# A change to a kernel

A Trainium2 kernel in raw Bass. Each change is traced through the code before it is run; then its result is given, and at the end why.

## The inputs

The reference program's inputs, by name, type and shape:

~~~text
x: float32 [3125, 256]
src: int32 [53125]
dst: int32 [53125]
edge_attr_3: float32 [53125, 3]
L0_gnn_W: float32 [256, 256]
L0_gnn_a_src: float32 [8, 32]
L0_gnn_a_dst: float32 [8, 32]
L0_gnn_edge_W: float32 [256, 3]
L0_gnn_edge_b: float32 [256]
L0_gnn_bias: float32 [256]
L1_gnn_W1l: float32 [256, 256]
L1_gnn_b1l: float32 [256]
L1_gnn_W1r: float32 [256, 256]
L1_gnn_W2l: float32 [256, 256]
L1_gnn_b2l: float32 [256]
L1_gnn_W2r: float32 [256, 256]
L1_gnn_W3l: float32 [256, 256]
L1_gnn_b3l: float32 [256]
L1_gnn_W3r: float32 [256, 256]
L2_gnn_W: float32 [256, 256]
L2_gnn_b: float32 [256]
L3_gnn_W0: float32 [256, 256]
L3_gnn_al0: float32 [4, 64]
L3_gnn_ar0: float32 [4, 64]
L3_gnn_b0: float32 [256]
L3_gnn_W1: float32 [256, 256]
L3_gnn_al1: float32 [4, 64]
L3_gnn_ar1: float32 [4, 64]
L3_gnn_b1: float32 [256]
~~~

## The kernel

This version passes the check below. Parts that the changes do not touch are left out, as marked.

~~~python
import concourse.bass as bass
from concourse import mybir
from contextlib import ExitStack
F32 = mybir.dt.float32
I32 = mybir.dt.int32
BF16 = mybir.dt.bfloat16
F16 = mybir.dt.float16
ALU = mybir.AluOpType
ACT = mybir.ActivationFunctionType
AX = mybir.AxisListType
N, E, D = 3125, 53125, 256
P = 128
FC = D // P
TILES = -(-E // P)
# ... lines 15 to 17 left out
CW = 4 * P
CHUNKS = [(0, P)] + [(lo, CW) for lo in range(P, NPAD, CW)]
NCH = len(CHUNKS)
# ... lines 21 to 23 left out
BIG = 1.0e30
EPS = 1e-5
TW = D + 16
T = 8
NG = TILES // T
SLOTS = T + 1
LINKS = T + 2
# ... lines 31 to 33 left out
ATT = [l for l in range(NL) if LAYERS[l][0] != "sum"]
# ... lines 35 to 44 left out
STORES = [[0, 0]]
for _c in range(NCH * (NL + 1)):
# ... lines 47 to 53 stand in the diff
TABLES_ASIDE = 16 * 4
ASIDE = 16 * 3 * 4
SUM_BUFS = 4
PENS = 3 * P + 1
TQ = TILES // 4
PARTS = 3
LANDED_BEFORE = {l: 16 * T * NG // SUM_BUFS * ATT.index(l) for l in ATT}
PACK = 4
PACKS = TILES // PACK
# ... lines 63 to 65 left out
NCK = -(-PACKS // CP)
CC = 448
WIDTHS = [CC] * (NCK - 1) + [200]
FULL = CP * (NCK - 1)
# ... lines 70 to 73 left out
NQ = ROWS // HQ
# ... lines 75 to 83 left out
def gnn_program(nc, a, out, stop):
    last_stage = NL - 1 if stop is None else stop
    ctx = ExitStack()
    with ctx:
        def sb(name, shape, dt=F32):
            return ctx.enter_context(nc.sbuf_tensor(name, shape, dt))
# ... lines 90 to 102 left out
        bias = sb("bias", [P, 7, FC])
        w_enc = sb("w_enc", [4 * PARTS * PARTS, D], BF16)
        ident = sb("ident", [P, P])
# ... lines 106 to 111 left out
        one = sb("one", [1, 1])
        head_of = {8: sb("head_of8", [8, FC, P]), 4: sb("head_of4", [4, FC, P])}
# ... lines 114 to 139 left out
        high_row = high_rows.rearrange("p (h e) -> p h e", h=2)
        near = sb("near", [P, 2, T, 4 * PARTS], BF16)
# ... lines 142 to 152 stand in the diff
        edge_hot = [low[:, b * T * P:(b + 1) * T * P].rearrange("p (t n) -> p t n", t=T) for b in range(2)]
        edge_sums = low[:, 2 * T * P:2 * T * P + 2 * (9 + D)].rearrange("p (b d) -> p b d", b=2)
# ... lines 155 to 188 left out
        al = sb("al", [P, 64])
        al3 = sb("al3", [P, 64])
# ... lines 191 to 204 stand in the diff
        other_f = sb("other_f", [4, FC])
        part = [rows[:, i * FC * CW:(i + 1) * FC * CW].rearrange("p (f n) -> p f n", f=FC) for i in range(4)]
# ... lines 207 to 211 left out
        def tb(w, b):
            at = 4 * FC * CW + CW + b * 4 * w
            return rows[:, at:at + 4 * w].rearrange("p (k w) -> p k w", k=4)
# ... lines 215 to 219 left out
        pens_of_tile = rT[0:TQ, 1, 640:640 + 4 * PENS].rearrange("p (j w) -> p j w", j=4)
        ps = ctx.enter_context(nc.psum_tensor("ps", [P, 8, 512], F32))
# ... lines 222 to 226 left out
        more_ps = ps[:, 6:8, 0:SPAN]
        alT_ps = ps[0:64, 5, 0:P]
# ... lines 229 to 235 stand in the diff
        gat_ex_ps = [ps[:, 1, b * 4 * T:(b + 1) * 4 * T].rearrange("p (t h) -> p t h", t=T) for b in range(2)]
        gat_max_ps = ps[0:32, 1, 128:256]
# ... lines 238 to 247 left out
        pen_ends = nc.dram_tensor("pen_ends", (2, TILES), F32, kind="Internal").ap()
        adjacency = nc.dram_tensor("adjacency", (NCK * P, ROWS * CC), F16, kind="Internal").ap()
        inverse_degrees = nc.dram_tensor("inverse_degrees", (1, NPAD), F32, kind="Internal").ap()
        pen_rows = nc.dram_tensor("pen_rows", (TILES, PENS), F32, kind="Internal").ap()
# ... lines 252 to 263 left out
        seg_landed = [sem("seg_landed0"), sem("seg_landed1")]
# ... lines 265 to 295 left out
        rescaled = sem("rescaled")
        al_ready = sem("al_ready")
        alT_ready = sem("alT_ready")
        scans_ready = sem("scans_ready")
        last_ready = sem("last_ready")
        carry_ready = sem("carry_ready")
        carryT_ready = sem("carryT_ready")
        shift_ready = sem("shift_ready")
        back_ready = sem("back_ready")
        ex_ready = sem("ex_ready")
        resc_ready = sem("resc_ready")
        resc_copied = sem("resc_copied")
        dve_step = sem("dve_step")
# ... lines 309 to 347 left out
        class Steps:
# ... lines 349 to 356 left out
            def done(self, ins):
                self.k += 1
                ins.then_inc(self.s, 1)
                return self.base + self.i * self.per + self.k
            def wait(self, at):
                self.eng.wait_ge(self.s, at)
            def then(self, ins):
                self.wait(self.done(ins))
# ... lines 365 to 368 left out
        def wait_alone(eng, s, value):
            eng.wait_ge(s, value)
            eng.sem_inc(passed, 1)
# ... lines 372 to 424 left out
        def src_rows(l, par):
            W = LAYERS[l][2]
            at = par * T * TW
            return rows[:, at:at + T * W].rearrange("p (t w) -> p t w", t=T)
# ... lines 429 to 451 left out
        def tables_landed(eng, l, par, h):
            if l == 0:
                eng.wait_ge(seg_landed[par], SEG_LOADS[l] * (h + 1))
            else:
                eng.wait_ge(gat_seg_landed[par], SEG_LOADS[l] * (NG // SEGS * (l - 5) + h + 1))
# ... lines 457 to 460 left out
        def edge_pe(pe, l, turns, sum_turns):
# ... lines 462 to 468 stand in the diff
            def encode(m, j, h, q):
# ... lines 470 to 474 left out
                for i in range(2):
                    k = 2 * q + i
                    ins = mm(enc_ps[:, i, :], attr[:, par, k * P:(k + 1) * P], w_enc[:, :], start=True, stop=True)
                ins.then_inc(enc_ready, 1)
            def spread(m, j, h, q):
# ... lines 480 to 485 left out
                for i in range(2):
                    k = 2 * q + i
                    ins = mm(ps[:, i, 0:TW], edge_turned[:, par, k, :], spans[:, k, :], start=True, stop=True)
                ins.then_inc(h_ready, 1)
            def turn_scores(n):
                if not (isinstance(n, int) and n == 0):
# ... lines 492 to 516 stand in the diff
                             start=k == 0, stop=k == T - 1)
                return ins
# ... lines 519 to 523 left out
            def turned(par):
                for f in range(FC):
                    nc.tensor.transpose(gat_ps[par][:, f * P:(f + 1) * P], edge_sums[:, par, f * P:(f + 1) * P], ident[:, :])
                return nc.tensor.transpose(edge_den_ps[par], edge_sums[:, par, D:D + 9], ident[:, :])
# ... lines 528 to 541 left out
            def step(g, h, j):
                n = None if is_last(g) else g + 1
                m = None if n is None or is_last(n) else n + 1
                of_m = (m, *next_group(j, h, 2))
                if m is not None:
# ... lines 547 to 550 left out
                if n is not None:
                    turn_scores(n)
# ... lines 553 to 565 stand in the diff
                    spread(*of_m, 3)
                if n is not None:
                    turn_back(n)
                turn_sums(g, j)
                if n is not None:
# ... lines 571 to 575 left out
            spread(1, 1, 0, 0)
            encode(1, 1, 0, 1)
# ... lines 578 to 587 stand in the diff
            gat_loop(pe, step)
        def adjacency_pe(pe):
            mm = nc.tensor.matmul
            pe.wait_ge(row_out, ROWS)
            for j in range(PACKS):
                if j >= 4:
                    pe.wait_ge(adj_copied, 2 * (j - 3))
                for k in range(PACK):
# ... lines 596 to 600 left out
                    for h, (at, end) in enumerate(HALVES):
                        ins = mm(adj_ps[j % 4][:, h, 0:(end - at) * SPAN], lo, hot[:, at * SPAN:end * SPAN],
                                 start=k == 0, stop=k == PACK - 1 and j % CP == 0)
                    ins.then_inc(key_used, 1)
                if j % CP > 0:
                    shared = pe.value_load(place[0:1, j:j + 1], min_val=0, max_val=CC)
                    pe.wait_ge(adj_copied, 2 * j)
                    for h, (at, end) in enumerate(HALVES):
                        of_row = adj_ps[j % 4][:, h, 0:(end - at) * SPAN].rearrange("p (t n) -> p t n", n=SPAN)
                        ins = mm(of_row[:, :, 0:1], ident16[:, :], adj_stage[j // CP % 2][:, at:end, bass.ds(shared, 1)],
# ... lines 611 to 613 left out
        def sum_pe(pe, l, turns, sum_turns):
            mm = nc.tensor.matmul
# ... lines 616 to 649 left out
        def gat_pe(pe, l, turns, sum_turns):
            mm = nc.tensor.matmul
            H = 4
            TH = T * H
# ... lines 654 to 663 left out
            def turn_scores(n):
                wait_alone(pe, al_ready, ag + n + 1)
                nc.tensor.transpose(alT_ps[0:TH, :], al3[:, 0:TH], ident[:, :]).then_inc(alT_ready, 1)
            def turn_back(n):
                wait_alone(pe, shift_ready, ag + n + 1)
                nc.tensor.transpose(back_ps[:, 0:TH], shifted[0:TH, :], ident[0:TH, 0:TH]).then_inc(back_ready, 1)
            def rescales(n, par):
                if not (isinstance(n, int) and n == 0):
                    pe.wait_ge(rescaled, ag + n)
                wait_alone(pe, ex_ready, ag + n + 1)
                mm(gat_resc_ps, head_any[:, :], resc_by_f[par][:, :], start=True, stop=True).then_inc(resc_ready, 1)
# ... lines 675 to 729 left out
        def node_pe(pe, s):
            mm = nc.tensor.matmul
# ... lines 732 to 778 left out
            def spread_rstd(i):
                n = CHUNKS[i][1]
                pe.wait_ge(diag_ready, lb + i + 1)
                mm(ps[:, 2, 0:n], mean_w[:, :], diag[:, 0:n], start=True, stop=True).then_inc(rstd_ready, 1)
# ... lines 783 to 834 left out
        def edge_act(act, l):
            H = 8
            TH = T * H
            def hot(g, par, half):
# ... lines 839 to 845 left out
                for k in range(4 * half, 4 * half + 4):
                    ins = nc.scalar.activation(edge_hot[par][:, k, :], iota[:, 0:P], ACT.Abs, scale=-1.0,
                                               bias=local[:, bass.ds(g * T + k, 1)])
                if half == 1:
                    ins.then_inc(hot_step, 1)
                    act.wait_ge(hot_step, g + 1)
                    nc.scalar.activation(edge_hot[par], edge_hot[par], ACT.Relu, scale=-1.0, bias=unit[:, :]).then_inc(onehot_ready, 1)
            def encoded(m, q):
                at = 4 * m + q
                act.wait_ge(enc_ready, at + 1)
                if not (isinstance(at, int) and at < 2):
                    act.wait_ge(prod_ready, at - 1)
                nc.scalar.activation(enc[:, q % 2, :, :].rearrange("p t (h d) -> p t h d", h=H)[:, :, :, 1:HEAD],
# ... lines 859 to 869 stand in the diff
            def node_sums_out(g, j):
# ... lines 871 to 874 left out
            def step(g, h, j):
                n = None if is_last(g) else g + 1
                m = None if n is None or is_last(n) else n + 1
                b = (j + 1) % SUM_BUFS
                if m is not None:
                    encoded(m, 0)
                    encoded(m, 1)
                if n is not None:
                    hot(n, b % 2, 0)
                if m is not None:
                    encoded(m, 2)
                if n is not None:
                    hot(n, b % 2, 1)
                if m is not None:
                    encoded(m, 3)
                node_sums_out(g, j)
                if n is not None:
# ... lines 892 to 894 left out
            nc.scalar.activation(enc.rearrange("p b t (h d) -> p (b t h) d", h=H)[:, :, 0:1], unit[:, :].unsqueeze(2).broadcast_to([P, 4 * H, 1]), ACT.Copy)
# ... lines 896 to 904 left out
        def gat_act(act, l):
            H = 4
            TH = T * H
            ag, gl = NG * ATT.index(l), NG * (l - 5)
            def hot(g, par):
                act.wait_ge(windows_done, ag + g - 1)
                for k in range(T):
                    ins = nc.scalar.activation(gat_hot[par][:, k, :], iota[:, 0:P], ACT.Abs, scale=-1.0,
                                               bias=local[:, bass.ds(g * T + k, 1)])
                ins.then_inc(hot_step, 1)
                act.wait_ge(hot_step, ag + g + 1)
                nc.scalar.activation(gat_hot[par], gat_hot[par], ACT.Relu, scale=-1.0, bias=unit[:, :]).then_inc(onehot_ready, 1)
            def weights(n, b):
                act.wait_ge(shift_ready, ag + n + 1)
# ... lines 919 to 923 left out
                nc.scalar.activation(src_rows(l, b)[:, :, D:D + H], exponents, ACT.Exp).then_inc(ex_ready, 1)
# ... lines 925 to 973 left out
        def node_act(act, s):
# ... lines 975 to 985 left out
            def stds(i):
                nk = CHUNKS[i][1] // P
                act.wait_ge(var_ready, lb + i + 1)
                nc.scalar.activation(std[:, i % 2, 0:nk], ps[:, 2, 0:nk], ACT.Sqrt, bias=eps[:, :]).then_inc(std_ready, 1)
# ... lines 990 to 1002 left out
            def roots_out(i):
                lo, n = CHUNKS[i]
                if s in ROOT_STAGES and not last:
                    act.wait_ge(root_ready, NCH * ROOT_STAGES.index(s) + i + 1)
                    for f in range(FC):
                        if s < 3:
                            ins = nc.scalar.activation(acc[:, f, lo:lo + n], ps[:, 4 + f, 0:n], ACT.Identity,
                                                       bias=bias[:, s + 1, f:f + 1])
# ... lines 1011 to 1041 left out
                    rows_out(i, 1)
        def edge_dve(dve, l, ch, turns, sum_turns):
# ... lines 1044 to 1050 stand in the diff
                par, turn = pair_of(j, h)
                dve.wait_ge(high_landed[par], 16 * (turn + 1))
                V.tensor_scalar(edge_turned[:, par, :, :].rearrange("p t e -> p (t e)"), high_row[:, par, :], rank[:, 0:1],
                                None, ALU.is_equal).then_inc(edge_turned_ready, 1)
            def products(m, q):
                at = 4 * m + q
                dve.wait_ge(enc_copied, at + 1)
                dve.wait_ge(h_ready, at + 1)
                V.tensor_tensor(prod[:, q % 2, :, :], enc[:, q % 2, :, :], h_ps[:, :, H:TW], ALU.mult).then_inc(prod_ready, 1)
            def reductions(m, q):
                if q == 0 and not (isinstance(m, int) and m == 0):
                    dve.wait_ge(al_ready, m)
                dve.wait_ge(prod_ready, 4 * m + q + 1)
                V.tensor_reduce(grid(al)[:, 2 * q:2 * q + 2, :], prod[:, q % 2, :, :].rearrange("p t (h d) -> p t h d", h=H),
                                AX.X, ALU.add).then_inc(reduced, 1)
# ... lines 1066 to 1073 stand in the diff
                dve.wait_ge(alT_ready, n + 1)
                aT, pn = alT_ps[0:TH, :], pens[0:TH, par, 0:P + 1]
                V.tensor_tensor_scan(fwd[0:TH, :], pn[:, 0:P], aT, -BIG, ALU.add, ALU.max)
# ... lines 1077 to 1102 stand in the diff
                    dve.wait_ge(ex_ready, g + 1)
                x = src_rows(l, b)[:, 4 * half:4 * half + 4, :]
                z = x[:, :, H:TW].rearrange("p t (h d) -> p t h d", h=H)[:, :, :, 1:HEAD]
                V.tensor_tensor(z, z, x[:, :, 0:H].unsqueeze(3).broadcast_to([P, 4, H, D // H]), ALU.mult).then_inc(msg_ready, 1)
            def rescale_node(g, par):
                node = V.value_load(base[0:1, bass.ds(g, 1)], min_val=0, max_val=N)
                if isinstance(g, int) and g == 0:
                    dve.wait_ge(acc_cleared, 1)
# ... lines 1111 to 1119 stand in the diff
                win = acc[:, :, bass.ds(node, P)]
                return V.tensor_tensor(win, win, gat_ps[par].rearrange("p (f n) -> p f n", f=FC), ALU.add)
            def add_group(g, par):
                node = V.value_load(base[0:1, bass.ds(g, 1)], min_val=0, max_val=N)
                dve.wait_ge(added, g + 1)
                dve.wait_ge(rescaled, g + 1)
# ... lines 1126 to 1146 left out
            def step(g, h, j):
                n = None if is_last(g) else g + 1
                m = None if n is None or is_last(n) else n + 1
                of_n, of_x = next_group(j, h, 1), next_group(j, h, 3)
                messages(g, j, 0)
                if m is not None and not is_last(m):
# ... lines 1153 to 1155 left out
                if m is not None:
                    products(m, 0)
                if n is not None:
                    edge_scores(n, *of_n)
                messages(g, j, 1)
                if m is not None:
                    reductions(m, 0)
                if n is not None:
                    scans(n, *of_n)
# ... lines 1165 to 1188 stand in the diff
                reductions(0, q)
            turned_hots(1, 1, 0)
            turned_hots(2, 2, 0)
            products(1, 0)
            edge_scores(0, 0, 0)
# ... lines 1194 to 1203 stand in the diff
            ch.flat()
            gat_loop(dve, step, ch, EDGE_STEPS)
            add_group(NG - 1, 1)
        def adjacency_dve(dve):
            V = nc.vector
            def lo_hots(b):
                if b > 1:
                    dve.wait_ge(key_used, LO_TILES * (b - 1))
                V.tensor_tensor(lo_hot[b % 2], iota16[:, 0:P].unsqueeze(1).broadcast_to([P, LO_TILES, P]),
                                lo_of[:, b * LO_TILES:(b + 1) * LO_TILES].unsqueeze(2).broadcast_to([P, LO_TILES, P]),
# ... lines 1214 to 1221 left out
        def sum_dve(dve, l, turns, sum_turns, more_turns):
# ... lines 1223 to 1227 left out
            for c in range(NCK):
# ... lines 1229 to 1234 left out
                if mean:
                    V.tensor_tensor(weighed[c % 2][:, :, 0:width], summed,
                                    norm[:, bass.ds(node, width)].unsqueeze(1).broadcast_to([P, FC, width]), ALU.mult).then_inc(window_weighed, 1)
# ... lines 1238 to 1242 left out
            def window(w):
                steps = [0]
                def then(ins):
                    steps[0] += 1
                    ins.then_inc(more_step, 1)
                    dve.wait_ge(more_step, more_turns.now() * MORE_STEPS + steps[0])
# ... lines 1249 to 1268 left out
                V.tensor_tensor(more_lo_hot, iota16[:, 0:P].unsqueeze(1).broadcast_to([P, PACK, P]),
                                lo_of[:, bass.ds(j * PACK, PACK)].unsqueeze(2).broadcast_to([P, PACK, P]), ALU.is_equal).then_inc(more_ready, 1)
                at = V.value_load(at_of[0:1, :], min_val=0, max_val=N)
# ... lines 1272 to 1278 left out
                if mean:
                    then(V.tensor_tensor(more_weighed, more_ps, norm[:, bass.ds(at, SPAN)].unsqueeze(1).broadcast_to([P, FC, SPAN]), ALU.mult))
# ... lines 1281 to 1289 left out
        def gat_dve(dve, l, ch, turns, sum_turns):
            V = nc.vector
            H = 4
            TH = T * H
            HL = H * LINKS
            ag, gl = NG * ATT.index(l), NG * (l - 5)
            node_reg = dve.alloc_register(f"node{l}")
            grid = lambda x: x[:, 0:TH].rearrange("p (t h) -> p t h", h=H)
# ... lines 1298 to 1301 left out
            def edge_scores(n, b, h):
                dve.wait_ge(er_ready, gl + n + 1)
                ch.then(V.tensor_reduce(grid(al), er_ps.rearrange("p t k h -> p t h k"), AX.X, ALU.add))
                rows_landed(dve, l, b, h)
                ch.then(V.tensor_tensor(grid(al), grid(al), src_rows(l, b)[:, :, D:D + H], ALU.add))
                V.scalar_tensor_tensor(al3[:, 0:TH], al[:, 0:TH], 0.2, al[:, 0:TH], ALU.mult, ALU.max).then_inc(al_ready, 1)
            def scans(n, j):
                dve.wait_ge(alT_ready, ag + n + 1)
                aT, pn = alT_ps[0:TH, :], gat_pens[j][0:TH, 0:P + 1]
                V.tensor_tensor_scan(fwd[0:TH, :], pn[:, 0:P], aT, -BIG, ALU.add, ALU.max)
                V.tensor_tensor_scan(bwd[0:TH, ::-1], pn[:, 1:P + 1][:, ::-1], aT[:, ::-1], -BIG, ALU.add,
# ... lines 1313 to 1332 stand in the diff
                dve.sem_inc(seg_free, 1)
            def messages(g, b, half):
                if half == 0:
                    dve.wait_ge(ex_ready, ag + g + 1)
                x = src_rows(l, b)[:, 4 * half:4 * half + 4, :]
                V.tensor_tensor(x[:, :, 0:D].rearrange("p t (h d) -> p t h d", h=H), x[:, :, 0:D].rearrange("p t (h d) -> p t h d", h=H),
                                gat_ex_ps[b % 2][:, 4 * half:4 * half + 4, :].unsqueeze(3).broadcast_to([P, 4, H, D // H]), ALU.mult).then_inc(msg_ready, 1)
            def rescale_node(g, par):
                node = V.value_load(base[0:1, bass.ds(g, 1)], min_val=0, max_val=N)
                dve.wait_ge(resc_ready, ag + g + 1)
                dve.wait_ge(added, ag + g + 1)
                col = acc[:, :, bass.ds(node, 1)]
                V.tensor_tensor(col, col, gat_resc_ps.unsqueeze(2), ALU.mult)
                dcol = den[0:H, bass.ds(node, 1)]
                V.tensor_tensor(dcol, dcol, resc_h[par][0:H, :], ALU.mult).then_inc(rescaled, 1)
# ... lines 1348 to 1352 left out
            def add_group(g, par):
                node = V.value_load(base[0:1, bass.ds(g, 1)], min_val=0, max_val=N)
                dve.wait_ge(added, ag + g + 1)
                dve.wait_ge(rescaled, ag + g + 1)
# ... lines 1357 to 1375 left out
            def step(g, h, j):
# ... lines 1377 to 1388 left out
                if n is not None:
                    carried_at = carry(n, b)
# ... lines 1391 to 1403 left out
        def node_dve(dve, s, ch):
# ... lines 1405 to 1424 left out
            def inputs(i):
# ... lines 1426 to 1446 left out
                else:
                    V.tensor_tensor(x, acc[:, :, lo:lo + n], both(norm[:, lo:lo + n]), ALU.mult).then_inc(to_act, 1)
# ... lines 1449 to 1460 left out
            def centred(i):
# ... lines 1462 to 1464 left out
                V.tensor_tensor(x, x, both(ps[:, 3, 0:n]), ALU.subtract).then_inc(c_ready, 1)
            def diagonals(i):
# ... lines 1467 to 1470 left out
                V.scalar_tensor_tensor(diag[:, 0:n].rearrange("p (k n) -> p k n", k=nk),
                                       ident[:, :].unsqueeze(1).broadcast_to([P, nk, P]), float(D),
                                       std[:, i % 2, 4:4 + nk].unsqueeze(2).broadcast_to([P, nk, P]),
                                       ALU.mult, ALU.mult).then_inc(diag_ready, 1)
# ... lines 1475 to 1526 left out
        def _(sp):
# ... lines 1528 to 1561 left out
            sp.dma_start(pen_rows.rearrange("(p j) w -> p j w", j=4), pens_of_tile).then_inc(tables_aside, 16)
            for j in range(2):
                sp.dma_start(pen_ends[j:j + 1, :].rearrange("o (p k) -> (o p) k", k=4), ends_of_tile[:, j, :]).then_inc(tables_aside, 16)
            sp.wait_ge(attr_split, 1)
            for k in range(PARTS):
                for j in range(PARTS):
                    at = 4 * (PARTS * k + j)
                    sp.dma_start(attr_parts[at:at + 4, :].rearrange("c (b n) -> (c b) n", n=ATTR), attr_part[:, k, :]).then_inc(aside, 16)
# ... lines 1570 to 1586 left out
            def load_adjacency(l):
                for c in range(NCK):
                    for q in range(NQ):
                        at = NQ * c + q
                        if c > 0:
                            sp.wait_ge(piece_used, NQ * NCK * (l - 1) + at - NQ + 1)
# ... lines 1593 to 1601 left out
            def edge_tables(x, h, par):
# ... lines 1603 to 1618 left out
                        node = sp.value_load(tile_base[0:1, bass.ds(x * T + k, 1)], min_val=0, max_val=NPAD - P)
                        sp.dma_start(spans[:, k, :], tables[0][bass.ds(node, P), :]).then_inc(span_landed[q], 16)
# ... lines 1621 to 1633 stand in the diff
                kind, H, _ = LAYERS[l]
                def seg(g, j, l=l, H=H):
                    done = NG * ATT.index(l) + 2
                    sp.wait_ge(seg_free, done if isinstance(g, int) else done - SEGS + g + 1)
                    sp.dma_start(gat_high[j], in_tiles[bass.ds(g, 1), :].partition_broadcast(P)).then_inc(gat_seg_landed[j], 16)
                    sp.dma_start(gat_pens[j][0:T * H, :],
                                 pen_rows[bass.ds(g * T, T), :].unsqueeze(1).broadcast_to([T, H, PENS])).then_inc(gat_seg_landed[j], 16)
                    sp.dma_start(gat_pen_row[:, j, :, 1:T + 1],
                                 pen_ends[:, bass.ds(g * T, T)].unsqueeze(1).broadcast_to([2, H, T])).then_inc(gat_seg_landed[j], 16)
# ... lines 1643 to 1663 left out
        def _(pool):
            one_left = Steps(pool, consts)
            one_left.then(nc.gpsimd.memset(ident[:, :], 0.0))
# ... lines 1667 to 1693 left out
            def split_rows(l):
                for i, (lo, n) in enumerate(CHUNKS):
                    nk, b, at = n // P, (NCH * l + i) % 2, lo // P
                    wait_alone(pool, row_out, ROWS * l + at + nk)
# ... lines 1698 to 1702 left out
                    nc.gpsimd.tensor_tensor(to[2], x, to[1], ALU.subtract).then_inc(parts_ready, 1)
# ... lines 1704 to 1746 left out
        def _(pe):
            mm = nc.tensor.matmul
# ... lines 1749 to 1787 left out
        def _(dve):
# ... lines 1789 to 1828 left out
            ends = ((slice(0, FULL), slice(0, NCK - 1), CC), (slice(FULL, PACKS), slice(NCK - 1, NCK), WIDTHS[-1]))
            for of, at, width in ends:
                first, out_of = pack[:, of].rearrange("p (c i) -> p c i", c=at.stop - at.start), more_upto[:, of].rearrange("p (c i) -> p c i", c=at.stop - at.start)
                ch.then(V.tensor_scalar(chunk_node[:, at].unsqueeze(2), first[:, :, 0:1], NPAD - width, None, ALU.min))
                ch.then(V.tensor_tensor(out_of, first, chunk_node[:, at].unsqueeze(2).broadcast_to(list(first.shape)), ALU.subtract))
                ch.then(V.tensor_scalar(unfit[:, of], more_upto[:, of], float(width - SPAN), None, ALU.is_gt))
                ch.then(V.scalar_tensor_tensor(more_upto[:, of], unfit[:, of], 2.0 * NPAD, more_upto[:, of], ALU.mult, ALU.add))
                ch.then(V.tensor_scalar(place[0:1, of], more_upto[0:1, of], float(width), None, ALU.min))
            ch.then(V.scalar_tensor_tensor(by_pack(key), unfit[:, :].unsqueeze(2).broadcast_to([P, PACKS, PACK]), float(KEYS), by_pack(key), ALU.mult, ALU.add))
            dve.sem_inc(keys_ready, 1)
            ch.then(V.tensor_tensor(more_upto[:, :], last_of_pack[:, :], pack[:, :], ALU.subtract))
            ch.then(V.tensor_scalar(whole, more_upto[:, :], 1.0 / SPAN, None, ALU.mult))
            ch.then(V.tensor_copy(more_before[:, :], whole))
            ch.then(V.scalar_tensor_tensor(more_upto[:, :], more_before[:, :], -float(SPAN), more_upto[:, :], ALU.mult, ALU.add))
            for low_end in (0.0, float(SPAN)):
                ch.then(V.scalar_tensor_tensor(more_before[:, :], more_upto[:, :], low_end, more_before[:, :], ALU.is_ge, ALU.add))
            ch.then(V.tensor_scalar(more_before[:, :], more_before[:, :], 1.0, None, ALU.subtract))
            ch.then(V.tensor_tensor(more_before[:, :], more_before[:, :], unfit[:, :], ALU.add))
            ch.then(V.tensor_tensor_scan(more_upto[:, :], more_before[:, :], more_before[:, :], 0.0, ALU.add, ALU.max))
            ch.then(V.tensor_tensor(more_before[:, :], more_upto[:, :], more_before[:, :], ALU.subtract))
# ... lines 1849 to 1851 left out
            ch.then(V.tensor_scalar(first_of_tile.unsqueeze(2), of_tile(dst_by_group)[:, :, 0:1], NPAD - P, None, ALU.min))
            V.tensor_tensor(of_tile(in_tile), of_tile(dst_by_group), first_of_tile.unsqueeze(2).broadcast_to([NG, T, P]), ALU.subtract)
            V.tensor_scalar(tile_at[:, :].unsqueeze(2), seg_of_tile[:, :, 1:2], NPAD - P, 4 * PARTS, ALU.min, ALU.mult)
            V.tensor_scalar(tile_base[:, :], dst_idx[0:1, :], NPAD - P, None, ALU.min)
            for at, x, y in ((0, slice(1, P + 2), slice(0, P + 1)), (P + 1, slice(1, P + 1), slice(0, 1)),
                             (2 * P + 1, slice(1, P + 1), slice(P + 1, P + 2))):
                a, b = seg_of_tile[:, :, x], seg_of_tile[:, :, y]
                ins = V.tensor_tensor(pens_of_tile[:, :, at:at + a.shape[2]], a, b.broadcast_to(list(a.shape)), ALU.not_equal)
            for j, (x, y) in enumerate(((P, 0), (P + 1, 1))):
                ins = V.tensor_tensor(ends_of_tile[:, j, :], seg_of_tile[:, :, x], seg_of_tile[:, :, y], ALU.not_equal)
            V.tensor_tensor(head_any[:, :], head_of[4][:, 0, :], head_of[4][:, 1, :], ALU.add)
# ... lines 1863 to 1876 stand in the diff
            for n in (1, 2):
# ... lines 1878 to 1884 left out
            for l in range(n_edge_layers):
# ... lines 1886 to 1889 left out
                    gat_dve(dve, l, ch, turns, sum_turns)
# ... lines 1891 to 1897 stand in the diff
       + ["dst_groups", "dst_seg", "last_row", "pack_row", "last_pack_row"])
# ... lines 1899 to 1949 left out
~~~

## The check

Each version is built for the chip and then run in the instruction-level simulator with its race detector on. The run must end, and the outputs must be finite and agree with the reference within bounds. A version can fail by a data race, a semaphore race, a deadlock, NaN or inf, wrong values, a read of memory that it has not written, or a refusal by the build. The simulator fills memory that was never written with NaN and refuses most reads of bytes that still belong to an earlier tile.

## Change 1, to the kernel above

~~~diff
--- before.py
+++ after.py
@@ -47,7 +47,7 @@
     _l = _c // NCH
     _in_hbm = 0 if _l in SUMS else 32 if _l in (5, 6) else 16
     STORES.append([v + _in_hbm * (b == _c % 2) for b, v in enumerate(STORES[-1])])
-SEG_LOADS = {0: 48, 5: 48, 6: 48}
+SEG_LOADS = {0: 64, 5: 48, 6: 48}
 SEGS = 4
 ATTR = 4 * PAD_E // P
 HEAD = D // 8 + 1
@@ -142,11 +142,14 @@
         split = sb("split", [P, 2, 4, 4 * PARTS], BF16)
         left = sb("left", [P, 2, 4, 4])
         gat_pen_row = sb("gat_pen_row", [2, SEGS, 4, LINKS])
-        edge_pen_row = sb("edge_pen_row", [1, 4 * 8 * SLOTS])
-        ends_row = sb("ends_row", [32, 4, LINKS])
-        linked = sb("linked", [32, 2 * (4 * LINKS + 2)])
-        carry_of = sb("carry_of", [32, 2 * 32])
-        edge_perm = sb("edge_perm", [65, 2, 8, SLOTS])
+        edge_pen_row = sb("edge_pen_row", [64, 2, 4, LINKS])
+        ends_row = sb("ends_row", [64, 4, LINKS])
+        linked = sb("linked", [64, 2 * (4 * LINKS + 2)])
+        carry_of = sb("carry_of", [64, 2 * 32])
+        head_at8 = sb("head_at8", [64, P])
+        head_sel8 = sb("head_sel8", [64, P])
+        other8 = sb("other8", [64, FC + 1])
+        resc8 = [sb(f"resc8{p}", [64, FC + 1]) for p in range(2)]
         tile_base = sb("tile_base", [1, TILES], I32)
         edge_turned = attr_all.rearrange("p (b t e) -> p b t e", b=2, t=T)
         low = rT[:, :, :].rearrange("p f n -> p (f n)")
@@ -191,14 +194,12 @@
         pens = sb("pens", [64, 2, PENS])
         gat_pens = [pens[:, 0, :], pens[:, 1, :]] + [w_table[1 + j][0:64, :, :].rearrange("p f d -> p (f d)")[:, 0:PENS] for j in range(2)]
         gat_high = [high_row[:, 0, :], high_row[:, 1, :]] + [w_table[3 + j][:, :, :].rearrange("p f d -> p (f d)").bitcast(BF16) for j in range(2)]
-        walks = sb("walks", [65, 2 * P])
+        walks = sb("walks", [64, 2 * P])
         fwd, bwd = walks[:, 0:P], walks[:, P:2 * P]
         segmax = sb("segmax", [64, P])
         shifted = sb("shifted", [64, P])
-        carry_row = sb("carry_row", [1, 2 * (8 * SLOTS + 1)])
-        carry_th = sb("carry_th", [1, 2, 64])
-        rescale = sb("rescale", [8, 1])
-        resc_f = [sb(f"resc_f{p}", [P, FC]) for p in range(2)]
+        rescale = sb("rescale", [64, 1])
+        resc_f = [sb(f"resc_f{p}", [P, FC + 1]) for p in range(2)]
         resc_h = [sb(f"resc_h{p}", [8, 1]) for p in range(2)]
         resc_by_f = [sb(f"resc_by_f{p}", [4, FC]) for p in range(2)]
         head_any = sb("head_any", [4, P])
@@ -229,7 +230,7 @@
         carry_ps = ps[0:64, 5, P:P + 2]
         edge_ps = ps[0:1, 5, 132:276]
         back_ps = ps[:, 5, 320:384]
-        resc_ps = ps[:, 5, 384:384 + FC]
+        resc_ps = ps[:, 5, 384:384 + FC + 1]
         er_ps = ps[:, 4, 0:4 * PARTS * T].rearrange("p (t k h) -> p t k h", t=T, k=PARTS)
         near_ps = [ps[:, 3 * b:3 * b + 3, 0:4 * TQ].rearrange("p c (w q) -> p c w q", w=4) for b in range(2)]
         gat_resc_ps = ps[:, 0, 0:FC]
@@ -462,7 +463,6 @@
             mm = nc.tensor.matmul
             H = 8
             TH = T * H
-            HS = H * SLOTS
             pe.wait_ge(row_out, ROWS * (l + 1))
             pe.wait_ge(tables_aside, TABLES_ASIDE)
             pe.wait_ge(aside, ASIDE + 16)
@@ -492,25 +492,13 @@
                     pe.wait_ge(resc_copied, n)
                 wait_alone(pe, al_ready, n + 1)
                 nc.tensor.transpose(alT_ps[0:TH, :], al3[:, 0:TH], ident[:, :]).then_inc(alT_ready, 1)
-            def edges(n):
-                wait_alone(pe, scans_ready, n + 1)
-                for j, ends in ((0, fwd[0:TH + 1, P - 1:P]), (1, bwd[0:TH + 1, 0:1])):
-                    ins = mm(edge_ps[:, j * HS:(j + 1) * HS], ends, edge_perm[:, j, :, :].rearrange("p h s -> p (h s)"),
-                             start=True, stop=True)
-                ins.then_inc(last_ready, 1)
-            def carries(n):
-                wait_alone(pe, carry_ready, n + 1)
-                for j in range(2):
-                    ins = mm(carry_ps[0:TH, j:j + 1], carry_th[:, j, 0:TH], one[:, :], start=True, stop=True)
-                ins.then_inc(carryT_ready, 1)
             def turn_back(n):
                 wait_alone(pe, shift_ready, n + 1)
                 nc.tensor.transpose(back_ps[:, 0:TH], shifted[0:TH, :], ident[0:TH, 0:TH]).then_inc(back_ready, 1)
             def rescales(n, b):
                 wait_alone(pe, ex_ready, n + 1)
-                for f in range(FC):
-                    ins = mm(resc_ps[:, f:f + 1], head_of[H][:, f, :], resc_h[b % 2][0:H, :], start=True, stop=True)
-                ins.then_inc(resc_ready, 1)
+                mm(resc_ps[:, 0:FC], head_at8[:, :], resc8[b % 2][:, 0:FC], start=True, stop=True)
+                mm(resc_ps[:, FC:FC + 1], head_sel8[:, :], resc8[b % 2][:, FC:FC + 1], start=True, stop=True).then_inc(resc_ready, 1)
             def sum_tiles(par, b, ks):
                 for k in ks:
                     ins = mm(edge_node_ps[par], edge_hot[par][:, k, :], src_rows(l, b)[:, k, 0:TW],
@@ -553,13 +541,9 @@
                 if m is not None:
                     spread(*of_m, 1)
                     encode(*of_m, 2)
-                if n is not None:
-                    edges(n)
                 if m is not None:
                     spread(*of_m, 2)
                     encode(*of_m, 3)
-                if n is not None:
-                    carries(n)
                 sums(g, j, 1, range(4, 6))
                 sum_tiles(j % 2, j, range(6, 8)).then_inc(node_ready, 1)
                 if m is not None:
@@ -578,10 +562,8 @@
             turn_scores(0)
             spread(1, 1, 0, 1)
             encode(1, 1, 0, 2)
-            edges(0)
             spread(1, 1, 0, 2)
             encode(1, 1, 0, 3)
-            carries(0)
             spread(1, 1, 0, 3)
             turn_back(0)
             rescales(0, 0)
@@ -859,11 +841,11 @@
                                      enc_ps.rearrange("p t (h d) -> p t h d", h=H), ACT.Relu).then_inc(enc_copied, 1)
             def weights(n, b):
                 act.wait_ge(shift_ready, n + 1)
-                nc.scalar.activation(resc_h[b % 2][0:H, :], rescale[0:H, :], ACT.Exp)
+                nc.scalar.activation(resc8[b % 2][:, :], other8[:, :], ACT.Exp, bias=rescale[:, :])
                 nc.scalar.activation(src_rows(l, b)[:, :, H:H + 1], unit[:, :].unsqueeze(2).broadcast_to([P, T, 1]), ACT.Copy)
                 act.wait_ge(back_ready, n + 1)
-                nc.scalar.activation(src_rows(l, b)[:, :, 0:H], back_ps[:, 0:TH].rearrange("p (t h) -> p t h", h=H),
-                                     ACT.Exp).then_inc(ex_ready, 1)
+                nc.scalar.activation(src_rows(l, b)[:, :, 0:H].rearrange("p t (b h) -> p t b h", b=2),
+                                     back_ps[:, 0:TH].rearrange("p (b t h) -> p t b h", b=2, t=T), ACT.Exp).then_inc(ex_ready, 1)
             def rescales(n, b):
                 act.wait_ge(resc_ready, n + 1)
                 nc.scalar.activation(resc_f[b % 2][:, :], resc_ps, ACT.Copy).then_inc(resc_copied, 1)
@@ -1044,7 +1026,7 @@
             V = nc.vector
             H = 8
             TH = T * H
-            HS = H * SLOTS
+            HL = 4 * LINKS
             node_reg = dve.alloc_register(f"node{l}")
             grid = lambda x: x[:, 0:TH].rearrange("p (t h) -> p t h", h=H)
             def turned_hots(x, j, h):
@@ -1066,8 +1048,9 @@
             def edge_scores(n, b, h):
                 dve.wait_ge(reduced, 4 * n + 4)
                 rows_landed(dve, l, b, h)
-                ch.then(V.tensor_tensor(grid(al), grid(al), src_rows(l, b)[:, :, 0:H], ALU.add))
-                V.scalar_tensor_tensor(al3[:, 0:TH], al[:, 0:TH], 0.2, al[:, 0:TH], ALU.mult, ALU.max).then_inc(al_ready, 1)
+                ch.then(V.tensor_tensor(al3[:, 0:TH].rearrange("p (b t h) -> p t b h", b=2, t=T), al[:, 0:TH].rearrange("p (t b h) -> p t b h", b=2, t=T),
+                                        src_rows(l, b)[:, :, 0:H].rearrange("p t (b h) -> p t b h", b=2), ALU.add))
+                V.scalar_tensor_tensor(al3[:, 0:TH], al3[:, 0:TH], 0.2, al3[:, 0:TH], ALU.mult, ALU.max).then_inc(al_ready, 1)
             def scans(n, j, h):
                 par, turn = pair_of(j, h)
                 tables_landed(dve, l, par, turn)
@@ -1077,26 +1060,23 @@
                 V.tensor_tensor_scan(bwd[0:TH, ::-1], pn[:, 1:P + 1][:, ::-1], aT[:, ::-1], -BIG, ALU.add,
                                      ALU.max).then_inc(scans_ready, 1)
             def carry(n, par):
-                dve.wait_ge(last_ready, n + 1)
-                pr = edge_pen_row[0:1, par * 2 * HS:(par + 1) * 2 * HS]
-                V.tensor_tensor_scan(carry_row[0:1, 0:HS], pr[:, 0:HS], edge_ps[:, 0:HS], -BIG, ALU.add, ALU.max)
-                ch.then(V.tensor_tensor_scan(carry_row[0:1, HS:2 * HS][:, ::-1], pr[:, HS:2 * HS][:, ::-1],
-                                             edge_ps[:, HS:2 * HS][:, ::-1], -BIG, ALU.add, ALU.max))
-                V.tensor_copy(edge_perm[TH:TH + 1, 0, :, 0:1],
-                              carry_row[0:1, 0:HS].rearrange("o (h s) -> o h s", h=H)[:, :, T:SLOTS])
-                into = carry_row[0:1, 0:2 * (HS + 1)].rearrange("o (j x) -> o j x", j=2)[:, :, 0:HS]
-                V.tensor_copy(carry_th[:, :, 0:TH].rearrange("o j (t h) -> o j h t", h=H),
-                              into.rearrange("o j (h s) -> o j h s", h=H)[:, :, :, 0:T]).then_inc(carry_ready, 1)
-            def maxima(n, par):
                 dve.wait_ge(scans_ready, n + 1)
+                ch.done(V.transpose(ends_row.rearrange("p h s -> p s h")[:, 1:T + 1, :], walks[0:TH, P - 1:P + 31]))
                 ch.then(V.tensor_tensor(segmax[0:TH, :], fwd[0:TH, :], bwd[0:TH, :], ALU.max))
-                dve.wait_ge(carryT_ready, n + 1)
+                pr = edge_pen_row[0:34, par, :, :].rearrange("p h s -> p (h s)")
+                ends = ends_row[0:34, :, :].rearrange("p h s -> p (h s)")
+                V.tensor_tensor_scan(linked[0:34, 0:HL], pr, ends, -BIG, ALU.add, ALU.max)
+                ch.then(V.tensor_tensor_scan(linked[0:34, HL:2 * HL][:, ::-1], pr[:, ::-1], ends[:, ::-1], -BIG, ALU.add, ALU.max))
+                V.tensor_copy(ends_row[0:34, :, 0:1], linked[0:34, 0:HL].rearrange("p (h s) -> p h s", h=4)[:, :, T:T + 1])
+                into = linked[:, :].rearrange("p (j x) -> p j x", j=2)[:, :, 0:HL].rearrange("p j (h s) -> p j s h", h=4)
+                return ch.done(V.transpose(carry_of[:, :].rearrange("p (j t h) -> p j t h", j=2, h=4), into[:, :, 0:T, :]))
+            def maxima(n, par, carried_at):
+                ch.wait(carried_at)
                 for j in range(2):
                     ch.then(V.scalar_tensor_tensor(segmax[0:TH, :], pens[0:TH, par, P + 1 + j * P:2 * P + 1 + j * P],
-                                                   carry_ps[0:TH, j:j + 1], segmax[0:TH, :], ALU.add, ALU.max))
+                                                   carry_of[:, 33 * j:33 * j + 1], segmax[0:TH, :], ALU.add, ALU.max))
                 V.tensor_tensor(shifted[0:TH, :], alT_ps[0:TH, :], segmax[0:TH, :], ALU.subtract)
-                V.tensor_scalar(rescale[0:H, :], carry_ps[0:H, 0:1], segmax[0:H, 0:1], 0.0, ALU.subtract,
-                                ALU.min).then_inc(shift_ready, 1)
+                V.tensor_scalar(rescale[:, :], carry_of[:, 0:1], segmax[:, 0:1], 0.0, ALU.subtract, ALU.min).then_inc(shift_ready, 1)
                 dve.sem_inc(seg_free, 1)
             def messages(g, b, half):
                 if half == 0:
@@ -1111,9 +1091,9 @@
                 dve.wait_ge(resc_copied, g + 1)
                 dve.wait_ge(added, g + 1)
                 col = acc[:, :, bass.ds(node, 1)]
-                V.tensor_tensor(col, col, resc_f[par][:, :].unsqueeze(2), ALU.mult)
+                V.tensor_tensor(col, col, resc_f[par][:, 0:FC].unsqueeze(2), ALU.mult)
                 dcol = den[0:H, bass.ds(node, 1)]
-                V.tensor_tensor(dcol, dcol, resc_h[par][0:H, :], ALU.mult).then_inc(rescaled, 1)
+                V.tensor_tensor(dcol, dcol, resc_f[par][0:H, FC:FC + 1], ALU.mult).then_inc(rescaled, 1)
             def add_window(node, par):
                 dwin = den[0:H + 1, bass.ds(node, P)]
                 V.tensor_tensor(dwin, dwin, edge_den_ps[par], ALU.add)
@@ -1165,24 +1145,20 @@
                 if m is not None:
                     products(m, 1)
                 if n is not None:
-                    carry(n, of_n[0] % 2)
+                    carried_at = carry(n, of_n[0] % 2)
                 if m is not None:
                     reductions(m, 1)
                     products(m, 2)
                 if n is not None:
-                    maxima(n, of_n[0] % 2)
+                    maxima(n, of_n[0] % 2, carried_at)
                 if m is not None:
                     reductions(m, 2)
                 rescale_node(g, j % 2)
                 if m is not None:
                     products(m, 3)
                     reductions(m, 3)
-            edge_row = edge_perm[TH:TH + 1, :, :, :]
-            V.memset(fwd[TH:TH + 1, :], 1.0)
-            V.memset(bwd[TH:TH + 1, :], 1.0)
-            ch.then(V.memset(edge_row, 0.0))
-            ch.then(V.memset(edge_row[:, 0, :, 0:1], -BIG))
-            ch.then(V.memset(edge_row[:, 1, :, T:SLOTS], -BIG))
+            V.memset(linked[:, :], 0.0)
+            ch.then(V.memset(ends_row[:, :, :], -BIG))
             turned_hots(0, 0, 0)
             for q in range(4):
                 products(0, q)
@@ -1194,10 +1170,10 @@
             reductions(1, 0)
             scans(0, 0, 0)
             products(1, 1)
-            carry(0, 0)
+            carried_at = carry(0, 0)
             reductions(1, 1)
             products(1, 2)
-            maxima(0, 0)
+            maxima(0, 0, carried_at)
             reductions(1, 2)
             products(1, 3)
             reductions(1, 3)
@@ -1313,20 +1289,20 @@
                                      ALU.max).then_inc(scans_ready, 1)
             def carry(n, j):
                 dve.wait_ge(scans_ready, ag + n + 1)
-                ch.done(V.transpose(ends_row.rearrange("p h s -> p s h")[:, 1:T + 1, :], walks[0:TH, P - 1:P + 31]))
+                ch.done(V.transpose(ends_row[0:TH, :, :].rearrange("p h s -> p s h")[:, 1:T + 1, :], walks[0:TH, P - 1:P + 31]))
                 ch.then(V.tensor_tensor(gat_max_ps, fwd[0:TH, :], bwd[0:TH, :], ALU.max))
                 pr = gat_pen_row[:, j, :, :].rearrange("p h s -> p (h s)")
                 ends = ends_row[0:2, :, :].rearrange("p h s -> p (h s)")
                 V.tensor_tensor_scan(linked[0:2, 0:HL], pr, ends, -BIG, ALU.add, ALU.max)
                 ch.then(V.tensor_tensor_scan(linked[0:2, HL:2 * HL][:, ::-1], pr[:, ::-1], ends[:, ::-1], -BIG, ALU.add, ALU.max))
                 V.tensor_copy(ends_row[0:2, :, 0:1], linked[0:2, 0:HL].rearrange("p (h s) -> p h s", h=H)[:, :, T:T + 1])
-                into = linked[:, :].rearrange("p (j x) -> p j x", j=2)[:, :, 0:HL].rearrange("p j (h s) -> p j s h", h=H)
-                return ch.done(V.transpose(carry_of[:, :].rearrange("p (j t h) -> p j t h", j=2, h=H), into[:, :, 0:T, :]))
+                into = linked[0:TH, :].rearrange("p (j x) -> p j x", j=2)[:, :, 0:HL].rearrange("p j (h s) -> p j s h", h=H)
+                return ch.done(V.transpose(carry_of[0:TH, :].rearrange("p (j t h) -> p j t h", j=2, h=H), into[:, :, 0:T, :]))
             def maxima(n, at, carried_at):
                 ch.wait(carried_at)
                 for j, into in ((0, gat_max_ps), (1, segmax[0:TH, :])):
                     ch.then(V.scalar_tensor_tensor(into, gat_pens[at][0:TH, P + 1 + j * P:2 * P + 1 + j * P],
-                                                   carry_of[:, 33 * j:33 * j + 1], gat_max_ps, ALU.add, ALU.max))
+                                                   carry_of[0:TH, 33 * j:33 * j + 1], gat_max_ps, ALU.add, ALU.max))
                 V.tensor_tensor(shifted[0:TH, :], alT_ps[0:TH, :], segmax[0:TH, :], ALU.subtract)
                 V.tensor_scalar(rescale[0:H, :], carry_of[0:H, 0:1], segmax[0:H, 0:1], 0.0, ALU.subtract,
                                 ALU.min).then_inc(shift_ready, 1)
@@ -1621,13 +1597,11 @@
                 if early and x == 0:
                     store_adjacency(range(NCK - 1, NCK))
                 sp.wait_ge(seg_free, x + 1)
-                sp.dma_start(pens[0:T * 8, par, :], pen_rows[bass.ds(x * T, T), :].unsqueeze(1).broadcast_to([T, 8, PENS])
-                             ).then_inc(seg_landed[par], 16)
                 for j in range(2):
-                    at = (2 * par + j) * 8 * SLOTS
-                    sp.dma_start(edge_pen_row[0:1, at:at + 8 * SLOTS].rearrange("o (h s) -> o h s", h=8)[:, :, 1 - j:SLOTS - j],
-                                 pen_ends[j:j + 1, bass.ds(x * T, T)].unsqueeze(1).broadcast_to([1, 8, T])
+                    sp.dma_start(pens[32 * j:32 * j + 32, par, :], pen_rows[bass.ds(x * T, T), :].unsqueeze(1).broadcast_to([T, 4, PENS])
                                  ).then_inc(seg_landed[par], 16)
+                    sp.dma_start(edge_pen_row[32 * j:32 * j + 2, par, :, 1:T + 1],
+                                 pen_ends[:, bass.ds(x * T, T)].unsqueeze(1).broadcast_to([2, 4, T])).then_inc(seg_landed[par], 16)
             for l in ATT:
                 if l >= n_edge_layers:
                     break
@@ -1863,14 +1837,18 @@
             ch.then(V.tensor_tensor(other_f[:, :].unsqueeze(2), head_of[4][:, :, 0:1], head_of[4][:, :, P - 1:P], ALU.max))
             V.tensor_copy(ident16[:, :], ident[:, :])
             V.memset(gat_pen_row[:, :, :, :], -BIG)
-            V.memset(edge_perm[:, :, :, :], 0.0)
-            V.memset(edge_pen_row[:, :], -BIG)
+            V.memset(edge_pen_row[:, :, :, :], -BIG)
+            V.memset(head_at8[:, :], 0.0)
+            V.memset(head_sel8[:, :], 0.0)
+            ch.then(V.memset(other8[:, :], 0.0))
+            for b in range(2):
+                V.tensor_copy(head_at8[32 * b:32 * b + 4, :], head_of[8][0:4, 0, :])
+                V.tensor_copy(head_sel8[32 * b:32 * b + 4, 4 * b:4 * b + 4], ident[0:4, 0:4])
+                V.memset(other8[32 * b:32 * b + 32, 1 - b:2 - b], -BIG)
             ch.then(ins)
             V.tensor_scalar(other_f[:, :], other_f[:, :], -1.0, BIG, ALU.add, ALU.mult)
             V.tensor_scalar(ends_of_tile, ends_of_tile, -BIG, None, ALU.mult)
             ch.then(V.tensor_scalar(pens_of_tile, pens_of_tile, -BIG, None, ALU.mult))
-            for j in range(2):
-                ch.then(V.tensor_copy(edge_perm[0:64, j, :, 1 - j:SLOTS - j], ident[0:64, 0:64].rearrange("p (t h) -> p h t", t=T)))
             dve.sem_inc(tables_ready, 1)
             dve.wait_ge(loaded, LOADED)
             dve.wait_ge(built_pe, 2)
@@ -1891,7 +1869,7 @@
                 else:
                     sum_dve(dve, l, turns, sum_turns, more_turns)
                 node_dve(dve, l, ch)
-EDGE_STEPS = 4 * 5
+EDGE_STEPS = 4 * 7
 GAT_STEPS = 4 * 8
 INS = (["xT", "src_idx", "dst_idx", "base_row", "biases", "w_edge", "attrT"] + [f"w_table{s}" for s in range(NL)]
        + ["w_root1", "w_root2", "w_root3"] + [f"{n}{s}" for s in (0, 5, 6) for n in ("w_out", "score_cols")]
~~~

### Trace

1. Hunks, in order.
- `SEG_LOADS[0]` becomes 64.
- SBUF: `edge_pen_row`, `ends_row`, `linked` and `carry_of` grow to 64 partitions; `head_at8`, `head_sel8`, `other8`, `resc8` are new; `edge_perm`, `carry_row`, `carry_th` go; `walks`, `rescale`, `resc_f` change shape.
- `resc_ps` becomes 3 columns (bank 5, 384:387).
- PE: `edges` and `carries` go; `rescales` becomes two matmuls.
- ACT `weights`: a biased Exp into `resc8`, and 4-D views for the score Exp.
- DVE: `al3` is head-split, `carry` uses transposes, `maxima` takes `carried_at`, `dcol` reads `resc_f`, and the layer's memsets change.
- GAT: slices to `0:TH`.
- SP: four loads per table. Setup: new constants. `EDGE_STEPS` is 28.

2. Do the load counts agree? `edge_tables` runs `for j in range(2)` with two `sp.dma_start`, each adding 16, so 64 per table. `tables_landed` waits 64, 128 and so on per parity. That equals `SEG_LOADS = {0: 64`.

3. Do the steps agree? `edge_scores` takes 1, `carry` takes 4 (`done`, `then`, `then`, `done`), `maxima` takes 2. Seven per group, for four groups 28: `EDGE_STEPS = 4 * 7`. The peeled group 0 stands ahead of `ch.flat()`.

4. Do removed blocks leave a waiter? `last_ready`, `carry_ready` and `carryT_ready` were waited on in `carries` and the old DVE functions, all replaced in the diff. The printed gat code does not use them. Other uses in left-out lines cannot be seen.

5. Is the carry arithmetic right? Rows of `walks` are 32b + 4t + h. The transpose of columns 127..158 puts forward ends on partition 32b and backward ends on 32b+1, at `ends_row[.., h, 1+t]`. The VectorE page describes independent 32×32 blocks, so the two blocks do not mix. HL is 40 and `linked` is 84 wide, so its j stride is 42. For j = 0 the view gives forward slot t; for j = 1 it gives backward slot t + 2, both exclusive of tile t. The second transpose puts them in `carry_of` columns 0 and 33, which `carry_of[:, 33 * j:33 * j + 1]` reads. Partitions 34..63 of `linked` hold the 0.0 of `V.memset(linked[:, :], 0.0)`, so no NaN enters.

6. Are first values present? Slot 0 and slot 9 of `ends_row` come from `memset(ends_row[:, :, :], -BIG)`. The scan over `0:34` reads pen rows 2..31, filled by `V.memset(edge_pen_row[:, :, :, :], -BIG)`. The Exp of `other8` plus `rescale` uses finite arguments: at most about -2e30, giving 0.

7. Is the rescale right? `head_at8` holds head h at rows h and 32 + h. `other8` kills column 1 for rows 0..31 and column 0 for rows 32..63. Column f therefore gives head 4f + p//32, and column 2 through `head_sel8` gives heads 0..7 on partitions 0..7. The second `start=True` clears only bits, per the PSUM page, and neither group accumulates further. The `resc_f` read in `dcol` for group n-2 precedes `maxima(n)` on DVE, whose `shift_ready` leads to the next overwrite.

8. Does the head order survive into `al3` and back? The write uses `al3 "p (b t h) -> p t b h"`, `al "p (t b h) -> p t b h"` and `src_rows "p t (b h) -> p t b h"`: all three are [128, 8, 2, 4]. `pens[32 * j:32 * j + 32]` is loaded as t, h for each half, which matches.

9. Now the inverse in `weights`. The output is `src_rows(l, b)[:, :, 0:H].rearrange("p t (b h) -> p t b h", b=2)`, shape [128, 8, 2, 4]. The input is `back_ps[:, 0:TH].rearrange("p (b t h) -> p b t h", b=2, t=T)`, shape [128, 2, 8, 4]. The second and third dimensions are exchanged. Both have 64 elements per partition, so only the shapes disagree.

10. What would a streamed run do? Element 4 of the output is (t=0, b=1, h=0), head 4 of tile 0. Element 4 of the input is (b=0, t=1, h=0), head 0 of tile 1. So even if accepted, nearly all weights land on the wrong tile and head, and layer 0's sums are wrong while finite. No reading of the line makes it correct.

11. Would the build take it? The printed code gives elementwise operands equal shapes: `unit[:, :].unsqueeze(2).broadcast_to([P, T, 1])` for a [P, T, 1] output, `chunk_node[:, at].unsqueeze(2)` for `first[:, :, 0:1]`, `resc_f[...].unsqueeze(2)` against `col`. Those unsqueezes do nothing for the element stream, so they suggest that shapes are compared. `V.transpose` is a counterexample with [64, 8, 4] against [64, 32], but it is not an elementwise operation. The Trainium skill does not say.

12. Setup ordering: does `ch.then(V.memset(other8[:, :], 0.0))` really wait for that memset? `ins`, the last `ends_of_tile` compare, is issued earlier, yet `ch.then(ins)` numbers it later. Its increment fires first. With count k0 before, increments arrive as `ins`, `other_f`, `other8`, while the `other8` step waits for k0 + 2. That value is met once `other_f` completes. The copies into `head_at8` and `head_sel8` and the `-BIG` memsets into `other8` then follow the zeroing memsets with no wait that covers them. The old text kept such pairs apart, as with `ch.then(V.memset(edge_row, 0.0))` before the partial memsets. This is a write-after-write on one engine in issue order; the VectorE page measures stale reads without a semaphore, not overtaken writes. It is a possible data race.

13. Remaining places: the GAT slices `0:TH` keep the old 32-partition shapes. Whether `head_of[8]` is finished before the DVE copies depends on left-out lines.

14. Weighing. The exchanged dimensions in `weights` are certain to spoil the kernel, and they are met first if the builder compares shapes, which the operand style suggests. If it does not, the race of step 12 comes next, then wrong values. The forecast is a refusal at build, with no route to a pass.

Verdict before the run: the build refuses it (chance of passing: 4 in 100).

### Result

The version failed with a data race.

~~~text
RaceCondition: Single-core race (core 0)
WRITE(head_at8) without proper synchronization with prior op WRITE(head_at8) which is DVE instruction #71, but this WRITE is only synchronized with DVE instructions through #67.
Prior Instruction I-28545 : DVE Memset out=[dt.float32@head_at8_set:[[128, 64], [1, 128]]] mode=Const constant=0 
Current Instruction I-28549 : DVE TensorCopy wait:S[dve_step]>=34 out=[dt.float32@head_at8_set:[[128, 4], [1, 128]]] in=[dt.float32@head_of8_set:[[256, 4], [1, 128]]] 
~~~

## Trying a fix

Step 12 found it: the wait `dve_step` >= 34 reaches only #67, the `other_f` maximum, so the zeroing of `head_at8`, #71, is not covered before `head_of8` is copied in. Counting `ins` before the `other8` memset makes that wait cover all three zeroing memsets.

~~~diff
--- before.py
+++ after.py
@@ -1841,4 +1841,5 @@
             V.memset(head_at8[:, :], 0.0)
             V.memset(head_sel8[:, :], 0.0)
+            ch.then(ins)
             ch.then(V.memset(other8[:, :], 0.0))
             for b in range(2):
@@ -1846,5 +1847,4 @@
                 V.tensor_copy(head_sel8[32 * b:32 * b + 4, 4 * b:4 * b + 4], ident[0:4, 0:4])
                 V.memset(other8[32 * b:32 * b + 32, 1 - b:2 - b], -BIG)
-            ch.then(ins)
             V.tensor_scalar(other_f[:, :], other_f[:, :], -1.0, BIG, ALU.add, ALU.mult)
             V.tensor_scalar(ends_of_tile, ends_of_tile, -BIG, None, ALU.mult)
~~~

With `ins` counted first, the wait after the `other8` memset needs all three increments, so the zeroing memsets are complete before the partial writes. The number of steps is unchanged, and `other_f` and `ends_of_tile` stay covered. The risk is a second fault that the setup race hid: the order of tile and head in the score exponential of `weights`, the new carry path, or the completion of `head_of[8]`. The counts in the printed lines agree, which favours a pass. Chance of passing: 68 in 100.

The patched version passed the check.

The pass shows no race, no NaN and no wrong value under the simulator; the patched version was not run on a chip. It cures the fault: the same waits stand in an order that covers the memsets, and nothing of the change is given up. The forecast's risk in `weights` was empty, since the printed input is `"p (b t h) -> p t b h"`. Its doubt about `head_of[8]` was a guess at left-out lines.

## Why change 1 failed

The rule, from the message: overlapping writes on DVE need a wait or an explicit drain that covers the earlier one, and a count proves only what its increments, in issue order, have reached. Before the change, the memset of `edge_perm` had `ch.then(ins)` and the `pens_of_tile` step, issued after it, ahead of the copies.

Harm on a chip is unclear: the VectorE page measures only stale reads without a semaphore, removed by one intervening op, and two memsets stand between this pair.

The trace in hindsight. Step 9 went wrong. It gave the score Exp's input as `"p (b t h) -> p b t h"`, but the printed line is `back_ps[:, 0:TH].rearrange("p (b t h) -> p t b h", b=2, t=T)`. Both sides are [128, 8, 2, 4], so steps 10 and 11 describe a fault that does not exist; the patched version leaves that line alone and passes. Copying the quote afresh would have shown it.

Step 12 had the true cause, with the right count, and named the writes it leaves uncovered. It then called the race only possible, although the missing wait is the same on every schedule; step 14 ranked it below the misread line.

Step 6 is loose too: only the entries of `other8` set to `-BIG` make Exp give 0; the others give the Exp of `rescale`.

To carry over. When a counted wait is added between an instruction's issue and the later `ch.then(ins)` that attaches its increment, list the increments in issue order and see which instruction the count really proves done. Before ranking a shape fault first, compare the quoted pattern with the printed line once more.
